# A change to a kernel

A Trainium2 kernel in raw Bass. Each change is traced through the code before it is run; then its result is given, and at the end why.

## The inputs

From the reference program:

~~~python
kernel_name = 'mk_adj_ffn_d2_adj_r2_249f7d'
~~~

The reference program's inputs, by name, type and shape:

~~~text
x: float32 [2048, 128]
adj: float32 [2048, 2048]
L0_gnn_gat_W: float32 [3, 128, 128]
L0_gnn_gat_a: float32 [3, 256, 1]
L0_gnn_edge_Wih: float32 [384, 128]
L0_gnn_edge_Whh: float32 [384, 128]
L0_gnn_edge_bih: float32 [384]
L0_gnn_edge_bhh: float32 [384]
L0_gnn_node_Wih: float32 [384, 128]
L0_gnn_node_Whh: float32 [384, 128]
L0_gnn_node_bih: float32 [384]
L0_gnn_node_bhh: float32 [384]
L0_ffn_W_fx: float32 [512, 128]
L0_ffn_b_fx: float32 [512]
L0_ffn_W_x: float32 [512, 128]
L0_ffn_b_x: float32 [512]
L0_ffn_W_slice: float32 [64, 64]
L0_ffn_b_slice: float32 [64]
L0_ffn_temperature: float32 [1, 8, 1, 1]
L0_ffn_hy_in_w: float32 [1168, 512]
L0_ffn_hy_conv_w: float32 [640, 3]
L0_ffn_hy_conv_b: float32 [640]
L0_ffn_hy_dt_bias: float32 [8]
L0_ffn_hy_A_log: float32 [8]
L0_ffn_hy_D: float32 [8]
L0_ffn_hy_fcD_w: float32 [8, 512]
L0_ffn_hy_norm_w: float32 [512]
L0_ffn_hy_out_w: float32 [512, 512]
L0_ffn_out_w: float32 [128, 512]
L0_ffn_out_b: float32 [128]
L1_gnn_H_v: float32 [128, 1]
L1_ffn_gamma: float32 [128]
L1_ffn_beta: float32 [128]
L1_ffn_Wr: float32 [128, 8]
L1_ffn_br: float32 [8]
L1_ffn_W1: float32 [8, 128, 256]
L1_ffn_b1: float32 [8, 256]
L1_ffn_W2: float32 [8, 256, 128]
L1_ffn_b2: float32 [8, 128]
~~~

## The kernel

This version passes the check below. Parts that the changes do not touch are left out, as marked.

~~~python
from contextlib import ExitStack
import numpy as np
import concourse.bass as bass
from concourse import mybir
ALU = mybir.AluOpType
ACT = mybir.ActivationFunctionType
AX = mybir.AxisListType
F32 = mybir.dt.float32
BF16 = mybir.dt.bfloat16
U8 = mybir.dt.uint8
P = 128
N = 2048
D = 128
NT = N // P
CH = 512
NC = N // CH
TC = CH // P
HEADS = 3
NS = 2 * HEADS
# ... lines 20 to 26 left out
SLOPES = 8
G = 64
DI = 512
CB = DI // P
EXPERTS = 8
# ... lines 32 to 37 left out
HY_DVE = numbered("bias_cols", "inv_temp", "slice_w", "slice_b1", "slice_b2", "slice_b", "snorm_eps", "snorm_inv", "tok_w", "snorm_n",
# ... lines 39 to 47 left out
def graph_block(nc: bass.Bass, a: dict, out: bass.AP):
    ctx = ExitStack()
    with ctx:
        def sb(name, shape, dt=F32):
            return ctx.enter_context(nc.sbuf_tensor(name, shape, dt))
        def sem(name):
            return ctx.enter_context(nc.semaphore(name))
        ps = ctx.enter_context(nc.psum_tensor("ps", [P, 8, CH], F32))
        ident = sb("ident", [P, P])
        noteye = sb("noteye", [P, P])
        eps_col = sb("eps_col", [P, 1])
        xr = sb("xr", [P, NT, D])
        hrow = sb("hrow", [P, NT, D])
        hT = sb("hT", [P, N])
        nsT = sb("nsT", [P, N])
        hW = sb("hW", [P, NT, HEADS * D])
        eb = sb("eb", [P, NS, N])
# ... lines 65 to 78 left out
        mv = sb("mv", [P, NT * 2])[:, :].rearrange("p (t s) -> p t s", t=NT)
        std = sb("std", [P, NT])[:, :]
        rstd = sb("rstd", [P, NT])[:, :]
        gatWT = sb("gatWT", [P, HEADS * D])[:, :]
        gatA = sb("gatA", [P, NS])[:, :].rearrange("p (s h) -> p s h", s=2)
        wa = sb("wa", [P, NS])[:, :]
        WT = [sb(f"WT{k}", [P, 3 * D])[:, :] for k in range(4)]
        gb = sb("gb", [P, 12])[:, :].rearrange("p (k g) -> p k g", k=4)
        gbs = sb("gbs", [P, 6])[:, :].rearrange("p (k g) -> p k g", k=2)
        diag = sb("diag", [P, NT])[:, :]
# ... lines 89 to 92 left out
        aT = [ring[:, s, :] for s in range(3)]
# ... lines 94 to 105 left out
        uu = [piece5(NT * NS).rearrange("p (t q) -> p t q", t=NT) for _ in range(4)]
        gr, gz = ([ring[:, 3, (2 * u + k) * CH:(2 * u + k + 1) * CH] for u in range(2)] for k in range(2))
        gts = [[ring[:, slot, u * CH:(u + 1) * CH] for u in range(2)] for slot in (4, 2)]
        swT = eb[:, 0:CB, :]
        sw = [ring[:, t % 4, (t // 4) * CH:(t // 4 + 1) * CH] for t in range(8)]
# ... lines 111 to 114 left out
        wx = cut_h(SLOPES * D).rearrange("p (h d) -> p h d", h=SLOPES)
        wsT = cut_h(G)
# ... lines 117 to 122 left out
        bx_cols = cut5(SLOPES * P).rearrange("p (h m) -> p h m", h=SLOPES)
# ... lines 124 to 128 left out
        bsl, bx, temp = cut5(G), cut5(SLOPES), cut5(SLOPES)
# ... lines 130 to 133 left out
        mx8 = [cut5(SLOPES) for _ in range(4)]
        rs8 = [cut5(SLOPES) for _ in range(4)]
# ... lines 136 to 152 left out
        cutp = cutter(pat[:, 0, :], N)
        zz, z1, y1, ysq = (cutp(CB * G).rearrange("p (k g) -> p k g", k=CB) for _ in range(4))
        bd = cutp(CB * P).rearrange("p (m r) -> p m r", m=CB)
# ... lines 156 to 161 stand in the diff
        wr, hv, gamma, beta = cute(EXPERTS), cute(1), cute(1), cute(1)
        b1 = cute(EXPERTS * HC).rearrange("p (e c) -> p e c", e=EXPERTS)
        b2, br, prio = cute(D), cute(EXPERTS), cute(EXPERTS)
        hid = pat[:, :, 0:2 * CH].rearrange("p u (c n) -> p u c n", c=HC)
# ... lines 166 to 170 left out
        ld_x = [sem(f"ld_x{q}") for q in range(NC)]
        ld_c, ld_gat, ld_gru = sem("ld_c"), sem("ld_gat"), sem("ld_gru")
        aT_in = [sem(f"aT_in{s}") for s in range(3)]
        dve_seq, u_sb = sem("dve_seq"), sem("u_sb")
# ... lines 175 to 182 stand in the diff
        aT_diag, neg_mm, neg_ok = sem("aT_diag"), sem("neg_mm"), sem("neg_ok")
        masks_ok, aT_used, masks_used, ns_sb, mres_sb = sem("masks_ok"), sem("aT_used"), sem("masks_used"), sem("ns_sb"), sem("mres_sb")
        bc_mm, bc_sb, eb_ok = sem("bc_mm"), sem("bc_sb"), sem("eb_ok")
        gru_mm, gru_r, gru_z, gru_t, gru_n, gru_out = (
            sem("gru_" + s) for s in ("mm", "r", "z", "t", "n", "out"))
        gbs_ok = sem("gbs_ok")
        row_in = [sem("row_in0"), sem("row_in1")]
        row_free, picked, s_ready, z_ready, p_ready = (
            sem(s) for s in ("row_free", "picked", "s_ready", "z_ready", "p_ready"))
        prep = sem("prep")
        e_copied, tp_ready, tp_out, mm_done, es_acc = (
            sem(s) for s in ("e_copied", "tp_ready", "tp_out", "mm_done", "es_acc"))
        rd_ok = sem("rd_ok")
        es_tp, es_T = sem("es_tp"), sem("es_T")
        x1_tp, x1_ok = sem("x1_tp"), sem("x1_ok")
        ld_slice, ld_hy = sem("ld_slice"), sem("ld_hy")
        hy_pe, hy_dve, hy_act = sem("hy_pe"), sem("hy_dve"), sem("hy_act")
# ... lines 200 to 206 stand in the diff
        g_prod, g_mask, g_min, g_score, g_exp, g_tp, g_out, g_mm, g_den, x3_ok = (
            sem("g_" + x) for x in ("prod", "mask", "min", "score", "exp", "tp", "out", "mm", "den", "x3_ok"))
        r_mm, r_dlt, r_exp, r_w, r_tp, r_wT, b2_mm, b2_ok = (
            sem(x) for x in ("r_mm", "r_dlt", "r_exp", "r_w", "r_tp", "r_wT", "b2_mm", "b2_ok"))
        up_mm, gelu_ok, down_mm, acc_ok = sem("up_mm"), sem("gelu_ok"), sem("down_mm"), sem("acc_ok")
# ... lines 212 to 214 left out
        MOE_LOADS = ((wr, "Wr"), (hv, "hv"), (gamma, "gamma"), (beta, "beta"), (b1, "b1"), (b2[0:EXPERTS, :], "b2"),
                     (br, "br"), (prio, "prio"))
        loop_waits = sem("loop_waits")
# ... lines 218 to 221 left out
        def _(sp):
            for q in range(NC):
                sp.dma_start(xr[:, q * TC:(q + 1) * TC, :],
                             a["x"][q * CH:(q + 1) * CH, :].rearrange("(t p) d -> p t d", p=P)).then_inc(ld_x[q], 16)
# ... lines 226 to 240 stand in the diff
                    sp.dma_start(gb, a["gru_b"]).then_inc(ld_gru, 16)
                    sp.dma_start(diag, a["diag"]).then_inc(ld_gru, 16)
            def rows(t, u, i):
                reached(sp, p_ready, 3 * (t - 1))
# ... lines 245 to 251 left out
            sp.wait_ge(es_T, NT)
            for to, name in ((wx[0:64, :, :], "wx"), (wsT[0:64, :], "wsT"), (bx[0:64, :], "bx"), (bsl, "b_slice"),
                             (temp, "temp")):
                sp.dma_start(to, a[name]).then_inc(ld_slice, 16)
            for to, name in HY_LOADS:
                sp.dma_start(to, a[name]).then_inc(ld_hy, 16)
            def rows2(t, u, i):
                reached(sp, g_prod, t - 1)
                reached(sp, g_mask, t - 1)
                sp.dma_start(arow[:, u, :], a["adj_t"][t, :, :] if isinstance(t, int) else
# ... lines 262 to 268 stand in the diff
                reached(sp, down_mm, 4 * (e - 1))
                for to, name in ((wexp[u][0], "W1"), (wexp[u][1], "W2")):
                    src = a[name][e] if isinstance(e, int) else a[name][bass.ds(e, 1)].rearrange(
                        "a p n -> (a p) n" if name == "W1" else "a p c n -> (a p) c n")
                    sp.dma_start(to, src).then_inc(ld_exp[u], 16)
# ... lines 274 to 281 left out
            for q in range(NC):
                sp.wait_ge(acc_ok, NC * (EXPERTS - 1) + q + 1)
                sp.dma_start(out[q * CH:(q + 1) * CH, :].rearrange("(t p) d -> p t d", p=P),
                             xr[:, q * TC:(q + 1) * TC, :]).then_inc(out_stored, 16)
            sp.wait_ge(out_stored, 16 * NC)
# ... lines 287 to 308 stand in the diff
                act.activation(mres[0:96, g * CH:(g + 1) * CH], ps[0:96, 4 + g, :], ACT.Copy).then_inc(mres_sb, 1)
                act.activation(nsT[:, g * CH:(g + 1) * CH], ps[:, g, :], ACT.Copy).then_inc(ns_sb, 1)
            for n in range(NS * NC):
                act.wait_ge(bc_mm, n + 1)
                act.activation(eb[:, n // NC, (n % NC) * CH:(n % NC + 1) * CH], ps[:, n % 4, :], ACT.Copy,
                               scale=-1.0).then_inc(bc_sb, 1)
# ... lines 315 to 324 left out
            def gru(n):
                act.wait_ge(gbs_ok, 1)
                gt = gts[n]
                for q in range(NC):
                    u, c = q % 2, n * NC + q
                    b = GRU_BANK(q)
                    act.wait_ge(gru_mm, 4 * c + 1)
                    if q >= 2:
                        act.wait_ge(gru_out, c - 1)
                    act.activation(gr[u], ps[:, b, :], ACT.Sigmoid, bias=gbs[:, n, 0:1]).then_inc(gru_r, 1)
                    act.wait_ge(gru_mm, 4 * c + 2)
                    act.activation(gz[u], ps[:, b + 1, :], ACT.Sigmoid, bias=gbs[:, n, 1:2]).then_inc(gru_z, 1)
                    act.wait_ge(gru_t, c + 1)
                    act.activation(gt[u], gt[u], ACT.Tanh, bias=gb[:, 2 * n, 2:3]).then_inc(gru_n, 1)
                    if n == 0 and q in (0, 1):
                        exps(0, q + 1)
# ... lines 341 to 349 left out
            def es_out(t, u):
                act.wait_ge(es_tp, t + 1)
                waited(act)
                act.activation(esT[:, bass.ds(t * P, P)], ps[:, 6 + u, 0:P], ACT.Copy,
                               scale=1.0 / HEADS).then_inc(es_T, 1)
# ... lines 355 to 361 left out
            steps(0, first=True)
            with act.Fori(1, NT // 2 - 1) as i:
                steps(i)
            steps(NT // 2 - 1, last=True)
# ... lines 366 to 372 stand in the diff
                               ACT.Copy).then_inc(sw_T, 1)
            for t in range(NT):
                act.wait_ge(lg_sub, t + 1)
                act.activation(sw[t % 8], sw[t % 8], ACT.Exp).then_inc(lg_exp, 1)
# ... lines 377 to 380 left out
            def hyd(name, ins):
                ins.then_inc(hy_act, 1)
                act.wait_ge(hy_act, HY_ACT[name])
            act.wait_ge(ld_hy, 16 * len(HY_LOADS))
            hyd("rate", act.activation(rate, alog, ACT.Exp))
            act.wait_ge(hy_dve, HY_DVE["dt_nabs"])
# ... lines 387 to 411 left out
            def g_evac(i, kk):
                k = 4 * i + kk
                for b in range(4):
# ... lines 415 to 417 left out
                    act.activation(pat[:, kk % 2, b * CH:(b + 1) * CH], ps[:, b, :], ACT.Copy).then_inc(g_out, 1)
            def g_steps(i, last=False):
                for kk in range(4):
# ... lines 421 to 433 stand in the diff
                for q in range(NC):
                    st = 8 * i + 4 * v + q
                    if not (first and st < 2):
                        act.wait_ge(down_mm, st - 1)
                    for c in range(HC):
                        act.wait_ge(up_mm, HC * st + c + 1)
                        waited(act)
                        act.activation(hid[:, q % 2, c, :], ps[:, 2 * (q % 2) + c, :], ACT.Gelu,
                                       bias=b1[:, 2 * i + v, c:c + 1] if isinstance(i, int) else
                                       b1[:, bass.ds(2 * i + v, 1), c]).then_inc(gelu_ok, 1)
            def router_T(g):
                act.wait_ge(r_tp, g + 1)
                act.activation(wT[:, g * CH:(g + 1) * CH], ps[0:EXPERTS, 6 + g % 2, :], ACT.Copy).then_inc(r_wT, 1)
# ... lines 447 to 458 left out
        def _(dve):
            count = [0]
            def link(ins):
                count[0] += 1
                ins.then_inc(dve_seq, 1)
                dve.wait_ge(dve_seq, count[0])
            def stats(t):
                dve.bn_stats(st6[:, t, :], xr[:, t, :]).then_inc(ln_bn, 1)
            def aggregate(n, ts):
                dve.wait_ge(ln_bn, n * NT + ts[-1] + 1)
                for t in ts:
                    ins = dve.bn_aggr(mv[:, t, :], st6[:, t, :])
# ... lines 471 to 496 stand in the diff
                dve.tensor_copy(parts[:, 1, :, 32 * c:32 * c + HEADS], src[:, :, swap[0]])
# ... lines 498 to 504 stand in the diff
                link(part(1, uu[1]))
                link(dve.tensor_tensor(uu[2], uu[1], parts[:, 0, :, 32:32 + NS], ALU.subtract))
                part(2, uu[2]).then_inc(parts_ok, 1)
            def masks_of(j):
                if j >= 3:
                    dve.wait_ge(masks_used, j - 2)
# ... lines 511 to 524 stand in the diff
            dve.tensor_copy(any_neg[:, :], ps[0:1, 6, 0:1]).then_inc(neg_ok, 1)
            def leaky(q):
                dve.wait_ge(bc_sb, NC * (q + 1))
                dve.scalar_tensor_tensor(eb[:, q, :], eb[:, q, :], GAT_ALPHA, eb[:, q, :],
                                         ALU.mult, ALU.min).then_inc(eb_ok, 1)
            for q in range(HEADS):
# ... lines 531 to 560 stand in the diff
                blk = arow[:, u, bass.ds(t * P, P)]
                dve.tensor_tensor(blk, blk, noteye[:, :], ALU.mult).then_inc(row_free, 1)
# ... lines 563 to 567 left out
            def score(i, kk, negatives):
                h, s, k = kk % 3, kk % RING, 6 * i + kk
                reached(dve, tp_ready, 4 * (k - 5))
                if negatives:
                    dve.tensor_copy(ring[:, s, :], eb[:, h, :]).then_inc(e_copied, 1)
# ... lines 573 to 603 left out
            def attention(negatives):
# ... lines 605 to 608 left out
                dve.wait_ge(gru_out, NC)
# ... lines 610 to 614 left out
            dve.wait_ge(eb_ok, HEADS)
            before = count[0]
            negative = dve.value_load(any_neg[0:1, 0:1], min_val=0, max_val=N * N)
            with dve.If(negative > 0):
                for q in range(HEADS, NS):
                    leaky(q)
                dve.wait_ge(eb_ok, NS)
                attention(True)
# ... lines 623 to 649 stand in the diff
            hyd("slice_b2", dve.tensor_tensor(by_head(b_slice), by_head(b_slice), spread(temp), ALU.mult))
            link(dve.memset(b_rows, 0.0))
            dve.memset(ones16[:, :], 1.0)
            rest = b_slice
            for n in range(3):
                link(dve.tensor_copy(b_part, rest))
                ins = dve.tensor_copy(b_rows[32 * n:32 * n + 1, :], b_part[32 * n:32 * n + 1, :])
                if n < 2:
# ... lines 658 to 686 stand in the diff
            hyd("snorm_eps", dve.tensor_scalar(rsn, snorm, 1e-5, None, ALU.add))
            hyd("snorm_inv", dve.reciprocal(rsn, rsn))
# ... lines 689 to 695 left out
            dve.wait_ge(hy_pe, HY_PE["tokens"])
# ... lines 697 to 736 left out
            cols = lambda v: v.unsqueeze(2).broadcast_to([P, CB, G])
# ... lines 738 to 751 left out
            for q in range(NC):
# ... lines 753 to 759 left out
                ts = range(q * TC, (q + 1) * TC)
# ... lines 761 to 778 left out
            def g_combine(i, kk):
# ... lines 780 to 784 left out
                dve.reciprocal(rden[:, s:s + 1], rden[:, s:s + 1]).then_inc(g_den, 1)
# ... lines 786 to 788 left out
                dve.scalar_tensor_tensor(x, ps[:, 4 + kk % 2, 0:D], rden[:, s:s + 1], x,
                                         ALU.mult, ALU.add).then_inc(x3_ok, 1)
# ... lines 791 to 793 left out
            def g_steps(i, first=False, last=False):
                for kk in range(4):
                    if not (last and kk + 3 >= 4):
# ... lines 797 to 802 stand in the diff
            with dve.Fori(1, NT // 4 - 1) as i:
# ... lines 804 to 815 stand in the diff
                link(dve.tensor_tensor(top, route, by_node(v), ALU.is_equal))
                link(dve.tensor_tensor(top, top, by_expert(prio), ALU.mult))
                link(dve.tensor_reduce(ky, top, AX.X, ALU.max))
                link(dve.tensor_tensor(hot, top, by_node(ky), ALU.is_equal))
                if hot is hot1:
                    link(dve.scalar_tensor_tensor(route, hot, -FAR, route, ALU.mult, ALU.add))
            dve.tensor_tensor(v2, v2, v1, ALU.subtract).then_inc(r_dlt, 1)
# ... lines 823 to 906 left out
        @block.tensor
        def _(pe):
# ... lines 909 to 940 stand in the diff
                    if m == 0:
                        pe.wait_ge(parts_ok, 1)
                    for g in range(NC):
                        cols = slice(g * CH, (g + 1) * CH)
                        pe.matmul(ps[0:96, 4 + g, :], parts[:, 0, m, :], masks[:, m % 3, 0, cols],
                                  start=(m == 0), stop=False)
                        ins = pe.matmul(ps[0:96, 4 + g, :], parts[:, 1, m, :], masks[:, m % 3, 1, cols],
                                        start=False, stop=(m == NT - 1))
                    ins.then_inc(masks_used, 1)
# ... lines 950 to 955 stand in the diff
                    pe.wait_ge(bc_sb, n - 3)
                pe.matmul(ps[:, n % 4, :], sel[0:96, n // NC, :], mres[0:96, g * CH:(g + 1) * CH],
# ... lines 958 to 965 left out
            def gru(n, srcT):
                for q in range(NC):
                    cols = slice(q * CH, (q + 1) * CH)
                    b = GRU_BANK(q)
                    c = n * NC + q
                    if n == 0:
                        if q == 0:
                            pe.wait_ge(ld_gru, 96)
                            pe.wait_ge(hw_sb, NT)
                            pe.wait_ge(neg_ok, 2)
                        if q == 1:
                            pe.wait_ge(bc_sb, NS * NC)
                    if n == 1 and q == 0:
                        pe.wait_ge(es_T, NT)
                    if q >= 2:
                        pe.wait_ge(gru_z, c - 1)
                        pe.wait_ge(gru_t, c - 1)
                    for gate in range(2):
                        w = slice(gate * D, (gate + 1) * D)
                        pe.matmul(ps[:, b + gate, :], WT[2 * n][:, w], srcT[:, cols], start=True, stop=False)
                        pe.matmul(ps[:, b + gate, :], WT[2 * n + 1][:, w], hT[:, cols],
# ... lines 987 to 993 stand in the diff
                s, k = kk % RING, 6 * i + kk
                pe.wait_ge(p_ready, k + 1)
# ... lines 996 to 1020 left out
            pe.wait_ge(gru_t, NC)
            pe.wait_ge(gru_z, NC)
            turn(0, 0)
            steps(0, first=True)
            with pe.Fori(1, NT // 2 - 1) as i:
                steps(i)
# ... lines 1027 to 1049 stand in the diff
                    pe.wait_ge(hy_dve, HY_DVE["slice_b"])
                if t % TC == 0:
                    pe.wait_ge(ln_hT, NC + t // TC + 1)
                if t >= 2:
                    pe.wait_ge(lg_sub, t - 1)
                pe.matmul(ps[:, 4 + t % 2, :], ones16[0:96, :], b_rows[0:96, :], start=True, stop=False)
                pe.matmul(ps[:, 4 + t % 2, :], hT[:, t * P:(t + 1) * P], w_slice, start=False, stop=True).then_inc(lg_mm, 1)
            def gather(t):
                pe.wait_ge(sw_ok, t + 1)
                if t == 0:
                    pe.wait_ge(ln_hT, 2 * NC)
# ... lines 1061 to 1161 left out
                ins.then_inc(g_mm, 1)
            def g_steps(i, last=False):
                for kk in range(4):
# ... lines 1165 to 1181 stand in the diff
                    ins = pe.transpose(ps[0:EXPERTS, 6 + g % 2, (t % TC) * P:(t % TC + 1) * P], wfull[:, t, :], ident[:, :])
                ins.then_inc(r_tp, 1)
            def second_bias(g):
# ... lines 1185 to 1190 left out
            def up(i, v, q, first=False):
                st = 8 * i + 4 * v + q
                if q == 0:
                    pe.wait_ge(ld_exp[v], 32 * (i + 1))
                for c in range(HC):
                    if not (first and st < 2):
                        pe.wait_ge(gelu_ok, HC * (st - 2) + c + 1)
                    pe.matmul(ps[:, 2 * (q % 2) + c, :], wexp[v][0][:, c * P:(c + 1) * P], hT[:, q * CH:(q + 1) * CH],
                              start=True, stop=True).then_inc(up_mm, 1)
            def down(i, v, q, first=False):
                v, i, q = (v, i, q) if q >= 0 else (1 - v, i - (1 - v), q + NC)
                st = 8 * i + 4 * v + q
                pe.wait_ge(gelu_ok, HC * (st + 1))
                if first and st < 2:
                    pe.wait_ge(r_w, 1)
                else:
                    pe.wait_ge(acc_ok, st - 1)
                for j in range(TC):
                    for c in range(HC):
                        ins = pe.matmul(ps[:, 4 + q % 2, j * P:(j + 1) * P], hid[:, q % 2, c, j * P:(j + 1) * P],
                                        wexp[v][1][:, c, :], start=(c == 0), stop=(c == HC - 1))
                ins.then_inc(down_mm, 1)
# ... lines 1213 to 1224 stand in the diff
            router_turn(2)
            router_turn(3)
            second_bias(0)
# ... lines 1228 to 1232 left out
            with pe.Fori(2, EXPERTS // 2) as i:
                expert(i, 0)
                expert(i, 1)
# ... lines 1236 to 1243 stand in the diff
    adj = i["adj"]
    T = lambda w: c(w.T)
    o = {"x": c(i["x"]), "adjT": c(adj.T), "adj_t": c(adj.reshape(NT, P, N)),
         "diag": c(np.diagonal(adj).reshape(NT, P).T)}
# ... lines 1248 to 1259 left out
    gru = ("L0_gnn_edge_", "L0_gnn_node_")
# ... lines 1261 to 1264 left out
    cols = lambda v: c(v.reshape(-1, P).T)
# ... lines 1266 to 1318 left out
~~~

## The check

Each version is built for the chip and then run in the instruction-level simulator with its race detector on. The run must end, and the outputs must be finite and agree with the reference within bounds. A version can fail by a data race, a semaphore race, a deadlock, NaN or inf, wrong values, a read of memory that it has not written, or a refusal by the build. The simulator fills memory that was never written with NaN and refuses most reads of bytes that still belong to an earlier tile.

## Change 1, to the kernel above

~~~diff
--- before.py
+++ after.py
@@ -156,6 +156,7 @@
         rms = cutp(G)
         val = pat[:, 1, 0:CB * D].rearrange("p (m d) -> p m d", m=CB)
         sbn = eb[:, 0, :]
+        xrow = eb[:, 3, :].rearrange("p (t d) -> p t d", t=NT)
         hv_cols = nsT[:, 0:D]
         cute = cutter(nsT[:, D:N], N - D)
         wexp = [(cute(HID), cute(HC * D).rearrange("p (c d) -> p c d", c=HC)) for _ in range(2)]
@@ -175,8 +176,6 @@
         out_stored = sem("out_stored")
         ln_bn, ln_stats, ln_std, ln_rstd, ln_row, ln_tp, ln_hT = (
             sem("ln_" + s) for s in ("bn", "stats", "std", "rstd", "row", "tp", "hT"))
-        LN_PARTS = (NC, 1, NC, 1)
-        LN_BEFORE = (0, NC, NC + 1, 2 * NC + 1)
         aggregated = [0]
         wa_mm, wa_sb, u_mm, parts_ok = sem("wa_mm"), sem("wa_sb"), sem("u_mm"), sem("parts_ok")
         hw_mm, hw_sb = sem("hw_mm"), sem("hw_sb")
@@ -200,7 +199,7 @@
         lg_mm, lg_max, lg_sub, lg_exp, lg_sum, sw_ok, sw_sum, sw_tp, sw_T, x2_mm, x2_ok, outb_ok = (
             sem(x) for x in ("lg_mm", "lg_max", "lg_sub", "lg_exp", "lg_sum", "sw_ok", "sw_sum", "sw_tp", "sw_T",
                              "x2_mm", "x2_ok", "outb_ok"))
-        ones_ok = sem("ones_ok")
+        ones_ok, lg_total = sem("ones_ok"), sem("lg_total")
         ld_moe, ld_exp = sem("ld_moe"), [sem("ld_exp0"), sem("ld_exp1")]
         hv_ok, sc_mm, sc_ok = sem("hv_ok"), sem("sc_mm"), sem("sc_ok")
         row2_in = [sem(f"row2_in{u}") for u in range(2)]
@@ -226,15 +225,20 @@
                 if q == 0:
                     sp.dma_start(ident[:, :], a["ident"]).then_inc(ld_c, 16)
                     sp.dma_start(noteye[:, :], a["noteye"]).then_inc(ld_c, 16)
-            sp.dma_start(gatWT, a["gat_WT"]).then_inc(ld_gat, 16)
-            sp.dma_start(gatA, a["gat_a"]).then_inc(ld_gat, 16)
+                if q == 1:
+                    sp.dma_start(aT[0], a["adjT"][0:P, :]).then_inc(aT_in[0], 16)
+                if q == 2:
+                    sp.dma_start(gatWT, a["gat_WT"]).then_inc(ld_gat, 16)
+                    sp.dma_start(gatA, a["gat_a"]).then_inc(ld_gat, 16)
+            sp.dma_start(aT[1], a["adjT"][P:2 * P, :]).then_inc(aT_in[1], 16)
             sp.dma_start(gatW, a["gat_W"]).then_inc(ld_gat, 16)
             sp.dma_start(sel[0:96, :, :], a["sel"]).then_inc(ld_gat, 16)
             for j in range(NT):
                 if j >= 3:
                     sp.wait_ge(aT_used, j - 2)
                     sp.wait_ge(masks_ok, j - 2)
-                sp.dma_start(aT[j % 3], a["adjT"][j * P:(j + 1) * P, :]).then_inc(aT_in[j % 3], 16)
+                if j >= 2:
+                    sp.dma_start(aT[j % 3], a["adjT"][j * P:(j + 1) * P, :]).then_inc(aT_in[j % 3], 16)
                 if j == 2:
                     for k in range(4):
                         sp.dma_start(WT[k], a["gru_WT"][k]).then_inc(ld_gru, 16)
@@ -262,7 +266,7 @@
                              a["adj_t"][bass.ds(t, 1), :, :].rearrange("a p n -> (a p) n")).then_inc(row2_in[u], 16)
             rows2(0, 0, 0)
             rows2(1, 1, 0)
-            sp.wait_ge(x1_tp, NT)
+            sp.wait_ge(x1_tp, NC)
             for to, name in MOE_LOADS:
                 sp.dma_start(to, a[name]).then_inc(ld_moe, 16)
             def expert(e, u):
@@ -287,22 +291,19 @@
         @block.scalar
         def _(act):
             def norm_std(n, q):
-                cols = slice(q * TC, (q + 1) * TC) if LN_PARTS[n] == NC else slice(0, NT)
-                act.wait_ge(ln_stats, LN_BEFORE[n] + q + 1)
+                cols = slice(q * TC, (q + 1) * TC)
+                act.wait_ge(ln_stats, n * NC + q + 1)
                 act.activation(std[:, cols], mv[:, cols, 1], ACT.Sqrt, bias=eps_col[:, 0:1]).then_inc(ln_std, 1)
+            def norm_out(n, q, bank):
+                act.wait_ge(ln_tp, n * NC + q + 1)
+                scaled = {"scale": gamma, "bias": beta} if n == 3 else {}
+                act.activation(hT[:, q * CH:(q + 1) * CH], ps[:, bank, :], ACT.Identity if n == 3 else ACT.Copy,
+                               **scaled).then_inc(ln_hT, 1)
             def norm_T(n, banks):
-                if n == 3:
-                    act.wait_ge(ld_moe, 16 * len(MOE_LOADS))
-                for g in range(NC):
-                    if g < LN_PARTS[n]:
-                        norm_std(n, g)
-                    act.wait_ge(ln_tp, n * NC + g + 1)
-                    if n == 3:
-                        act.activation(hT[:, g * CH:(g + 1) * CH], ps[:, banks[g], :], ACT.Identity,
-                                       scale=gamma, bias=beta).then_inc(ln_hT, 1)
-                        continue
-                    act.activation(hT[:, g * CH:(g + 1) * CH], ps[:, banks[g], :], ACT.Copy).then_inc(ln_hT, 1)
-            norm_T(0, (0, 1, 2, 3))
+                for q in range(NC):
+                    norm_std(n, q)
+                    norm_out(n, q, banks[q])
+            norm_T(0, (4, 5, 6, 7))
             act.wait_ge(aT_used, NT)
             act.wait_ge(masks_used, NT)
             for g in range(NC):
@@ -366,7 +367,10 @@
             es_out(NT - 2, 0)
             es_out(NT - 1, 1)
             gru(1)
-            norm_T(1, (0, 1, 2, 3))
+            for q in range(NC):
+                norm_std(1, q)
+            for q in range(NC):
+                norm_out(1, q, q)
             def sw_out(t):
                 act.wait_ge(sw_tp, t + 1)
                 act.activation(swT[:, :, t * P:(t + 1) * P], ps[:, t % 2, :].rearrange("p (m n) -> p m n", m=CB),
@@ -421,13 +425,20 @@
                     g_evac(i, kk)
                     if not (last and kk + 2 >= 4):
                         g_exps(i, kk + 2)
+                    if last and kk == 1:
+                        for q in range(NC - 1):
+                            norm_std(3, q)
             g_exps(0, 0)
             g_exps(0, 1)
             g_steps(0)
             with act.Fori(1, NT // 4 - 1) as i:
                 g_steps(i)
             g_steps(NT // 4 - 1, last=True)
-            norm_T(3, (4, 5, 6, 7))
+            act.wait_ge(ld_moe, 16 * len(MOE_LOADS))
+            for q in range(NC - 1):
+                norm_out(3, q, 6 + q % 2)
+            norm_std(3, NC - 1)
+            norm_out(3, NC - 1, 6 + (NC - 1) % 2)
             act.wait_ge(r_dlt, 1)
             act.activation(ew, v2, ACT.Exp).then_inc(r_exp, 1)
             def gelus(i, v, first=False):
@@ -471,26 +482,34 @@
                 ins.then_inc(ln_stats, 1)
             def finish(n, q):
                 cols = slice(q * TC, (q + 1) * TC)
-                dve.wait_ge(ln_std, LN_BEFORE[n] + (q + 1 if LN_PARTS[n] == NC else 1))
+                dve.wait_ge(ln_std, n * NC + q + 1)
                 dve.reciprocal(rstd[:, cols], std[:, cols]).then_inc(ln_rstd, 1)
                 dve.wait_ge(ln_rstd, n * NC + q + 1)
                 for t in range(q * TC, (q + 1) * TC):
-                    dve.tensor_scalar(hrow[:, t, :], xr[:, t, :], mv[:, t, 0:1], rstd[:, t:t + 1],
+                    dve.tensor_scalar((hrow if n < 3 else xrow)[:, t, :], xr[:, t, :], mv[:, t, 0:1], rstd[:, t:t + 1],
                                       ALU.subtract, ALU.mult).then_inc(ln_row, 1)
-            def norm_by_chunk(n, chunk_ready):
-                for q in range(NC):
-                    chunk_ready(q)
-                    ts = range(q * TC, (q + 1) * TC)
-                    for t in ts:
-                        stats(t)
-                    aggregate(n, ts)
-                    finish(n, q)
+            def chunk(q):
+                return range(q * TC, (q + 1) * TC)
+            def without_diagonal(j):
+                dve.wait_ge(aT_in[j % 3], 16 * (j // 3 + 1))
+                blk = aT[j % 3][:, j * P:(j + 1) * P]
+                dve.tensor_tensor(blk, blk, noteye[:, :], ALU.mult).then_inc(aT_diag, 1)
             dve.memset(eps_col[:, :], EPS)
             link(dve.memset(parts, 0.0))
-            norm_by_chunk(0, lambda q: dve.wait_ge(ld_x[q], 16))
+            for q in range(NC + 1):
+                if q < NC:
+                    dve.wait_ge(ld_x[q], 16)
+                    for t in chunk(q):
+                        stats(t)
+                    aggregate(0, chunk(q))
+                if q >= 1:
+                    finish(0, q - 1)
+                if q == 2:
+                    dve.wait_ge(ld_c, 32)
+                    without_diagonal(0)
             dve.memset(n_one[:, :], 1.0)
             dve.wait_ge(wa_mm, 1)
-            dve.tensor_copy(wa, ps[:, 7, 0:NS]).then_inc(wa_sb, 1)
+            dve.tensor_copy(wa, ps[:, 4, 0:NS]).then_inc(wa_sb, 1)
             swap = (slice(HEADS, NS), slice(0, HEADS))
             def part(c, src):
                 dve.tensor_copy(parts[:, 0, :, 32 * c:32 * c + NS], src)
@@ -498,7 +517,7 @@
                 return dve.tensor_copy(parts[:, 1, :, 32 * c + HEADS:32 * c + NS], src[:, :, swap[1]])
             def split():
                 dve.wait_ge(u_mm, 1)
-                dve.tensor_copy(uu[0], ps[:, 6, 0:NT * NS].rearrange("p (t q) -> p t q", t=NT)).then_inc(u_sb, 1)
+                dve.tensor_copy(uu[0], ps[:, 5, 0:NT * NS].rearrange("p (t q) -> p t q", t=NT)).then_inc(u_sb, 1)
                 dve.wait_ge(u_sb, 1)
                 link(part(0, uu[0]))
                 link(dve.tensor_tensor(uu[1], uu[0], parts[:, 0, :, 0:NS], ALU.subtract))
@@ -511,14 +530,15 @@
                 dve.tensor_scalar(masks[:, j % 3, 0, :], aT[j % 3], 0.0, None, ALU.is_gt)
                 dve.tensor_scalar(masks[:, j % 3, 1, :], aT[j % 3], 0.0, 0.0, ALU.is_lt, ALU.add,
                                   accum_out=n_neg[:, j:j + 1]).then_inc(masks_ok, 1)
+            without_diagonal(1)
             for j in range(NT):
-                dve.wait_ge(aT_in[j % 3], 16 * (j // 3 + 1))
-                blk = aT[j % 3][:, j * P:(j + 1) * P]
-                dve.tensor_tensor(blk, blk, noteye[:, :], ALU.mult).then_inc(aT_diag, 1)
                 dve.wait_ge(aT_diag, j + 1)
                 masks_of(j)
-                if j == 1:
+                if j == 0:
+                    without_diagonal(2)
                     split()
+                elif j + 2 < NT:
+                    without_diagonal(j + 2)
             dve.wait_ge(masks_ok, NT)
             dve.tensor_reduce(n_neg1[:, :], n_neg[:, :], AX.X, ALU.add).then_inc(neg_ok, 1)
             dve.wait_ge(neg_mm, 1)
@@ -531,30 +551,32 @@
                 leaky(q)
             dve.wait_ge(ld_gru, 96)
             dve.tensor_tensor(gbs, gb[:, 0:4:2, :], gb[:, 1:4:2, :], ALU.add).then_inc(gbs_ok, 1)
+            def gru_start(n, q):
+                gt, u, c, b = gts[n], q % 2, n * NC + q, GRU_BANK(q)
+                dve.wait_ge(gru_r, c + 1)
+                dve.wait_ge(gru_mm, 4 * c + 3)
+                link(dve.scalar_tensor_tensor(gt[u], ps[:, b + 2, :], gb[:, 2 * n + 1, 2:3], gr[u],
+                                              ALU.add, ALU.mult))
+                dve.wait_ge(gru_mm, 4 * c + 4)
+                dve.tensor_tensor(gt[u], gt[u], ps[:, b + 3, :], ALU.add).then_inc(gru_t, 1)
+            def gru_end(n, q):
+                gt, u, c = gts[n], q % 2, n * NC + q
+                cols = slice(q * CH, (q + 1) * CH)
+                dve.wait_ge(gru_n, c + 1)
+                dve.wait_ge(gru_z, c + 1)
+                link(dve.tensor_tensor(gr[u], hT[:, cols], gt[u], ALU.subtract))
+                link(dve.tensor_tensor(gr[u], gr[u], gz[u], ALU.mult))
+                if n == 0:
+                    dve.tensor_tensor(nsT[:, cols], gr[u], gt[u], ALU.add).then_inc(gru_out, 1)
+                else:
+                    link(dve.tensor_tensor(gr[u], gr[u], gt[u], ALU.add))
+                    dve.tensor_tensor(nsT[:, cols], nsT[:, cols], gr[u], ALU.add).then_inc(gru_out, 1)
             def gru(n):
-                gt = gts[n]
                 for q in range(NC + 1):
                     if q < NC:
-                        u, c = q % 2, n * NC + q
-                        b = GRU_BANK(q)
-                        dve.wait_ge(gru_r, c + 1)
-                        dve.wait_ge(gru_mm, 4 * c + 3)
-                        link(dve.scalar_tensor_tensor(gt[u], ps[:, b + 2, :], gb[:, 2 * n + 1, 2:3], gr[u],
-                                                      ALU.add, ALU.mult))
-                        dve.wait_ge(gru_mm, 4 * c + 4)
-                        dve.tensor_tensor(gt[u], gt[u], ps[:, b + 3, :], ALU.add).then_inc(gru_t, 1)
+                        gru_start(n, q)
                     if q >= 1:
-                        u, c = (q - 1) % 2, n * NC + q - 1
-                        cols = slice((q - 1) * CH, q * CH)
-                        dve.wait_ge(gru_n, c + 1)
-                        dve.wait_ge(gru_z, c + 1)
-                        link(dve.tensor_tensor(gr[u], hT[:, cols], gt[u], ALU.subtract))
-                        link(dve.tensor_tensor(gr[u], gr[u], gz[u], ALU.mult))
-                        if n == 0:
-                            dve.tensor_tensor(nsT[:, cols], gr[u], gt[u], ALU.add).then_inc(gru_out, 1)
-                        else:
-                            link(dve.tensor_tensor(gr[u], gr[u], gt[u], ALU.add))
-                            dve.tensor_tensor(nsT[:, cols], nsT[:, cols], gr[u], ALU.add).then_inc(gru_out, 1)
+                        gru_end(n, q - 1)
             def tile_prep(i, u, negatives):
                 t = 2 * i + u
                 dve.wait_ge(row_in[u], 16 * (i + 1))
@@ -623,27 +645,37 @@
             count[0] = before
             with dve.Else():
                 attention(False)
-            gru(1)
-            for t in range(NT):
-                q = t // TC
-                dve.wait_ge(x1_tp, (q + 1) * TC)
-                dve.scalar_tensor_tensor(xr[:, t, :], ps[:, X1_BANK(q), (t % TC) * P:(t % TC + 1) * P],
-                                         diag[:, t:t + 1], xr[:, t, :], ALU.mult, ALU.add).then_inc(x1_ok, 1)
-                if t % TC == TC - 1:
-                    dve.wait_ge(x1_ok, t + 1)
-                    for r in range(t - TC + 1, t + 1):
-                        stats(r)
             def hyd(name, ins):
                 ins.then_inc(hy_dve, 1)
                 dve.wait_ge(hy_dve, HY_DVE[name])
-            dve.wait_ge(ld_slice, 80)
-            hyd("bias_cols", dve.tensor_copy(bx_cols[0:64, :, :], bx[0:64, :].unsqueeze(2).broadcast_to([64, SLOPES, P])))
-            hyd("inv_temp", dve.tensor_scalar(temp, temp, 1e-6, None, ALU.max))
-            link(dve.reciprocal(temp, temp))
+            def first_residual(q):
+                dve.wait_ge(x1_tp, q + 1)
+                for t in chunk(q):
+                    dve.scalar_tensor_tensor(xr[:, t, :], ps[:, GRU_BANK(q) + 3, (t % TC) * P:(t % TC + 1) * P],
+                                             diag[:, t:t + 1], xr[:, t, :], ALU.mult, ALU.add).then_inc(x1_ok, 1)
+                dve.wait_ge(x1_ok, (q + 1) * TC)
+                for t in chunk(q):
+                    stats(t)
+                aggregate(1, chunk(q))
+            for q in range(NC + 1):
+                if q >= 1:
+                    gru_end(1, q - 1)
+                if q < NC:
+                    gru_start(1, q)
+                    if q >= 1:
+                        first_residual(q - 1)
+                if q == NC - 2:
+                    dve.wait_ge(ld_slice, 80)
+                    hyd("bias_cols", dve.tensor_copy(bx_cols[0:64, :, :],
+                                                     bx[0:64, :].unsqueeze(2).broadcast_to([64, SLOPES, P])))
+                    hyd("inv_temp", dve.tensor_scalar(temp, temp, 1e-6, None, ALU.max))
+                    link(dve.reciprocal(temp, temp))
             by_head = lambda v: v.rearrange("p (h g) -> p h g", h=SLOPES)
             spread = lambda v: v.unsqueeze(2).broadcast_to([P, SLOPES, G])
             dve.wait_ge(hy_pe, HY_PE["slice_w"])
             hyd("slice_w", dve.tensor_tensor(by_head(w_slice), by_head(ps[:, 4, :]), spread(temp), ALU.mult))
+            first_residual(NC - 1)
+            finish(1, 0)
             dve.wait_ge(hy_pe, HY_PE["slice_b"])
             hyd("slice_b1", dve.tensor_tensor(by_head(b_slice), by_head(ps[:, 5, :]),
                                               bsl.unsqueeze(1).broadcast_to([P, SLOPES, G]), ALU.add))
@@ -658,29 +690,26 @@
                     link(dve.tensor_tensor(b_rest[n], rest, b_part, ALU.subtract))
                     rest = b_rest[n]
             hyd("slice_b", ins)
-            aggregate(1, range(NT))
-            for q in range(NC):
+            for q in range(1, NC):
                 finish(1, q)
             dve.memset(ones, 1.0).then_inc(ones_ok, 1)
-            def slice_in(t):
-                dve.wait_ge(lg_mm, t + 1)
-                if t >= 8:
-                    dve.wait_ge(sw_tp, t - 7)
-                    dve.wait_ge(sw_sum, t - 7)
-                lg = by_head(ps[:, 4 + t % 2, :])
-                dve.tensor_reduce(mx8[t % 4], lg, AX.X, ALU.max).then_inc(lg_max, 1)
-                dve.wait_ge(lg_max, t + 1)
-                dve.tensor_tensor(by_head(sw[t % 8]), lg, spread(mx8[t % 4]), ALU.subtract).then_inc(lg_sub, 1)
-            def slice_out(t):
-                dve.wait_ge(lg_exp, t + 1)
-                link(dve.tensor_reduce(rs8[t % 4], by_head(sw[t % 8]), AX.X, ALU.add))
-                dve.reciprocal(rs8[t % 4], rs8[t % 4]).then_inc(lg_sum, 1)
-            for t in range(NT):
-                slice_in(t)
+            for t in range(NT + 2):
+                if t < NT:
+                    dve.wait_ge(lg_mm, t + 1)
+                    lg = by_head(ps[:, 4 + t % 2, :])
+                    dve.tensor_reduce(mx8[t % 4], lg, AX.X, ALU.max).then_inc(lg_max, 1)
                 if t >= 2:
-                    slice_out(t - 2)
-            slice_out(NT - 2)
-            slice_out(NT - 1)
+                    dve.wait_ge(lg_exp, t - 1)
+                    dve.tensor_reduce(rs8[(t - 2) % 4], by_head(sw[(t - 2) % 8]), AX.X, ALU.add).then_inc(lg_total, 1)
+                if t < NT:
+                    if t >= 8:
+                        dve.wait_ge(sw_tp, t - 7)
+                        dve.wait_ge(sw_sum, t - 7)
+                    dve.wait_ge(lg_max, t + 1)
+                    dve.tensor_tensor(by_head(sw[t % 8]), lg, spread(mx8[t % 4]), ALU.subtract).then_inc(lg_sub, 1)
+                if t >= 2:
+                    dve.wait_ge(lg_total, t - 1)
+                    dve.reciprocal(rs8[(t - 2) % 4], rs8[(t - 2) % 4]).then_inc(lg_sum, 1)
             dve.wait_ge(ld_hy, 16 * len(HY_LOADS))
             dve.wait_ge(hy_pe, HY_PE["snorm"])
             snorm = ps[:, 7, :]
@@ -797,6 +826,14 @@
                         g_scores(i, kk + 3)
                     if not (first and kk < 1):
                         g_combine(i, kk - 1)
+                    if last and kk == 0:
+                        for q in range(NC - 1):
+                            aggregate(3, chunk(q))
+                    if last and kk == 2:
+                        finish(3, 0)
+                        finish(3, 1)
+                    if last and kk == 3:
+                        finish(3, 2)
             for kk in range(3):
                 g_scores(0, kk)
             g_steps(0, first=True)
@@ -804,12 +841,11 @@
                 g_steps(i)
             g_steps(NT // 4 - 1, last=True)
             g_combine(NT // 4 - 1, 3)
-            aggregate(3, range(NT))
-            for q in range(NC):
-                finish(3, q)
+            aggregate(3, chunk(NC - 1))
+            finish(3, NC - 1)
             by_node = lambda v: v.unsqueeze(2).broadcast_to([P, NT, EXPERTS])
             by_expert = lambda v: v.unsqueeze(1).broadcast_to([P, NT, EXPERTS])
-            dve.wait_ge(r_mm, 1)
+            dve.wait_ge(r_mm, NC)
             link(dve.tensor_tensor(route, ps[:, 4, 0:NT * EXPERTS].rearrange("p (t e) -> p t e", t=NT), by_expert(br), ALU.add))
             for v, hot in ((v1, hot1), (v2, hot2)):
                 link(dve.tensor_reduce(v, route, AX.X, ALU.max))
@@ -909,32 +945,39 @@
             def norm_turn(n, q, bank):
                 for t in range(q * TC, (q + 1) * TC):
                     pe.wait_ge(ln_row, n * NT + t + 1)
-                    ins = pe.transpose(ps[:, bank, (t % TC) * P:(t % TC + 1) * P], hrow[:, t, :], ident[:, :])
+                    ins = pe.transpose(ps[:, bank, (t % TC) * P:(t % TC + 1) * P], (hrow if n < 3 else xrow)[:, t, :], ident[:, :])
                 ins.then_inc(ln_tp, 1)
             def norm_T(n, banks):
                 for q in range(NC):
                     norm_turn(n, q, banks[q])
             pe.wait_ge(ld_c, 32)
-            norm_T(0, (0, 1, 2, 3))
-            pe.wait_ge(ld_gat, 64)
+            def neighbour_sums(j):
+                pe.wait_ge(aT_diag, j + 1)
+                pe.wait_ge(ln_row, j + 1)
+                for g in range(NC):
+                    cols = slice(g * CH, (g + 1) * CH)
+                    ins = pe.matmul(ps[:, g, :], hrow[:, j, :], aT[j % 3][:, cols],
+                                    start=(j == 0), stop=(j == NT - 1))
+                ins.then_inc(aT_used, 1)
+            norm_turn(0, 0, 4)
+            norm_turn(0, 1, 5)
+            neighbour_sums(0)
+            norm_turn(0, 2, 6)
+            norm_turn(0, 3, 7)
+            pe.wait_ge(ld_gat, 32)
+            pe.wait_ge(ln_hT, 1)
             for h in range(HEADS):
-                ins = pe.matmul(ps[:, 7, h:NS:HEADS], gatWT[:, h * D:(h + 1) * D], gatA[:, :, h], start=True, stop=True)
+                ins = pe.matmul(ps[:, 4, h:NS:HEADS], gatWT[:, h * D:(h + 1) * D], gatA[:, :, h], start=True, stop=True)
             ins.then_inc(wa_mm, 1)
             pe.wait_ge(wa_sb, 1)
             pe.wait_ge(ln_hT, NC)
             for t in range(NT):
-                ins = pe.matmul(ps[:, 6, t * NS:(t + 1) * NS], hT[:, t * P:(t + 1) * P], wa, start=True, stop=True)
+                ins = pe.matmul(ps[:, 5, t * NS:(t + 1) * NS], hT[:, t * P:(t + 1) * P], wa, start=True, stop=True)
             ins.then_inc(u_mm, 1)
-            for j in range(NT + 2):
+            neighbour_sums(1)
+            for j in range(2, NT + 2):
                 if j < NT:
-                    pe.wait_ge(aT_diag, j + 1)
-                    if j == 0:
-                        pe.wait_ge(ln_hT, NC)
-                    for g in range(NC):
-                        cols = slice(g * CH, (g + 1) * CH)
-                        ins = pe.matmul(ps[:, g, :], hrow[:, j, :], aT[j % 3][:, cols],
-                                        start=(j == 0), stop=(j == NT - 1))
-                    ins.then_inc(aT_used, 1)
+                    neighbour_sums(j)
                 if j >= 2:
                     m = j - 2
                     pe.wait_ge(masks_ok, m + 1)
@@ -950,6 +993,7 @@
             for n in range(NS * NC):
                 g = n % NC
                 if n < NC:
+                    pe.wait_ge(ld_gat, 64)
                     pe.wait_ge(mres_sb, g + 1)
                     pe.wait_ge(ns_sb, g + 1)
                 else:
@@ -987,7 +1031,29 @@
                                   start=False, stop=True).then_inc(gru_mm, 1)
                     w = slice(2 * D, 3 * D)
                     pe.matmul(ps[:, b + 2, :], WT[2 * n + 1][:, w], hT[:, cols], start=True, stop=True).then_inc(gru_mm, 1)
+                    if n == 1 and q >= 2:
+                        pe.wait_ge(x1_ok, (q - 1) * TC)
                     pe.matmul(ps[:, b + 3, :], WT[2 * n][:, w], srcT[:, cols], start=True, stop=True).then_inc(gru_mm, 1)
+                    if n == 1 and q >= 1:
+                        if q == NC - 1:
+                            slice_weights()
+                        rows_turn(q - 1)
+            def rows_turn(q):
+                pe.wait_ge(gru_out, NC + q + 1)
+                for t in range(q * TC, (q + 1) * TC):
+                    ins = pe.transpose(ps[:, GRU_BANK(q) + 3, (t % TC) * P:(t % TC + 1) * P],
+                                       nsT[:, t * P:(t + 1) * P], ident[:, :])
+                ins.then_inc(x1_tp, 1)
+            def slice_weights():
+                pe.wait_ge(ld_slice, 80)
+                pe.wait_ge(gru_z, 2 * NC - 1)
+                for h in range(SLOPES):
+                    ins = pe.matmul(ps[:, 4, h * G:(h + 1) * G], wx[0:64, h, :], wsT[0:64, :], start=True, stop=True)
+                ins.then_inc(hy_pe, 1)
+                pe.wait_ge(hy_dve, HY_DVE["bias_cols"])
+                for h in range(SLOPES):
+                    ins = pe.matmul(ps[:, 5, h * G:(h + 1) * G], bx_cols[0:64, h, :], wsT[0:64, :], start=True, stop=True)
+                ins.then_inc(hy_pe, 1)
             gru(0, nsT)
             def turn(i, kk):
                 kk, i = (kk, i) if kk < 6 else (kk - 6, i + 1)
@@ -1027,23 +1093,7 @@
             steps(NT // 2 - 1, last=True)
             es_turn(NT - 1, 1)
             gru(1, esT)
-            for t in range(NT):
-                q = t // TC
-                if t % TC == 0:
-                    pe.wait_ge(gru_out, NC + q + 1)
-                    if q == 0:
-                        pe.wait_ge(gru_t, 2 * NC)
-                        pe.wait_ge(gru_z, 2 * NC)
-                pe.transpose(ps[:, X1_BANK(q), (t % TC) * P:(t % TC + 1) * P], nsT[:, t * P:(t + 1) * P],
-                             ident[:, :]).then_inc(x1_tp, 1)
-            pe.wait_ge(ld_slice, 80)
-            for h in range(SLOPES):
-                ins = pe.matmul(ps[:, 4, h * G:(h + 1) * G], wx[0:64, h, :], wsT[0:64, :], start=True, stop=True)
-            ins.then_inc(hy_pe, 1)
-            pe.wait_ge(hy_dve, HY_DVE["bias_cols"])
-            for h in range(SLOPES):
-                ins = pe.matmul(ps[:, 5, h * G:(h + 1) * G], bx_cols[0:64, h, :], wsT[0:64, :], start=True, stop=True)
-            ins.then_inc(hy_pe, 1)
+            rows_turn(NC - 1)
             norm_T(1, (0, 1, 2, 3))
             def logits(t):
                 if t == 0:
@@ -1165,17 +1215,20 @@
                     if not (last and kk + 1 >= 4):
                         g_turn(i, kk + 1)
                     g_attend(i, kk)
+                    if last and kk == 2:
+                        norm_turn(3, 0, 6)
+                        norm_turn(3, 1, 7)
             g_turn(0, 0)
             g_steps(0)
             with pe.Fori(1, NT // 4 - 1) as i:
                 g_steps(i)
             g_steps(NT // 4 - 1, last=True)
-            norm_T(3, (4, 5, 6, 7))
-            for t in range(NT):
-                if t % TC == 0:
-                    pe.wait_ge(ln_hT, 3 * NC + t // TC + 1)
-                ins = pe.matmul(ps[:, 4, t * EXPERTS:(t + 1) * EXPERTS], hT[:, t * P:(t + 1) * P], wr, start=True, stop=True)
-            ins.then_inc(r_mm, 1)
+            def router_logits(q):
+                pe.wait_ge(ln_hT, 3 * NC + q + 1)
+                for t in range(q * TC, (q + 1) * TC):
+                    ins = pe.matmul(ps[:, 4, t * EXPERTS:(t + 1) * EXPERTS], hT[:, t * P:(t + 1) * P], wr,
+                                    start=True, stop=True)
+                ins.then_inc(r_mm, 1)
             def router_turn(g):
                 reached(pe, r_wT, g - 1)
                 for t in range(g * TC, (g + 1) * TC):
@@ -1213,12 +1266,20 @@
             def expert(i, v, first=False):
                 for q in range(NC):
                     up(i, v, q, first)
-                    if first and v == 0 and q < 2:
-                        if q == 1:
-                            down(i, v, 0, first)
-                        continue
                     down(i, v, q - 1, first)
-            expert(0, 0, first=True)
+            pe.wait_ge(ln_hT, 3 * NC + 1)
+            norm_turn(3, 2, 6)
+            router_logits(0)
+            router_logits(1)
+            up(0, 0, 0, first=True)
+            up(0, 0, 1, first=True)
+            router_logits(2)
+            norm_turn(3, 3, 7)
+            router_logits(3)
+            for q in range(2, NC):
+                down(0, 0, q - 2, first=True)
+                up(0, 0, q, first=True)
+            down(0, 0, 2, first=True)
             router_turn(0)
             router_turn(1)
             expert(0, 1, first=True)
@@ -1236,8 +1297,6 @@
             down(EXPERTS // 2 - 1, 1, NC - 1)
 def GRU_BANK(q):
     return 4 if q % 2 == 0 else 0
-def X1_BANK(q):
-    return q
 def lay_out(inputs):
     c = np.ascontiguousarray
     i = {k: np.asarray(v) for k, v in inputs.items()}
~~~

### Trace

1. The hunks in order:
 - `xrow` names `eb[:, 3, :]`. `LN_PARTS` and `LN_BEFORE` go, and `lg_total` is added.
 - SP interleaves `aT[0]`, `gatWT`, `gatA` among the x loads, then issues `aT[1]`, `gatW`, `sel`. The `j` loop loads from 2. The MoE wait becomes `x1_tp` NC.
 - ACT splits `norm_T` into `norm_std` and `norm_out`. Norm 0 uses banks 4-7, and norm 3 uses banks 6 and 7.
 - DVE pipelines norm 0, adds `without_diagonal`, and reads `wa` from bank 4 and `uu` from bank 5.
 - DVE splits `gru` into start and end, adds `first_residual`, reorders the slice loop, and does part of norm 3 inside the last `g_steps`. `r_mm` is waited at NC.
 - PE gets `neighbour_sums`, a wait `ld_gat` 32 with 64 later, `rows_turn`, `slice_weights` inside gru(1), and `router_logits` around the first expert.

2. Is the aT ring still safe? Slots 0 and 1 are loaded up front and have no earlier occupant in the printed lines. Load 3 enters slot 0 after `aT_used` 1 and `masks_ok` 1. Load 15 enters slot 0 after 13 and 13, so tile 12 is finished. Each `aT_in[s]` has one DMA in flight at a time, and the DVE waits at 16, 32 and so on. The ring holds.

3. Can the mask loop deadlock? DVE j=0 does masks 0, diagonal 2 and `split()`. `split()` waits `u_mm`, which PE issues before `neighbour_sums(1)`; PE reaches it after `wa_sb`, which DVE increments earlier. At j=3, `masks_of(3)` needs `masks_used` 1. PE gives that in trip j=2 after `aT_diag` 3 and `parts_ok`, both from DVE j=0. `without_diagonal(5)` needs load 5, hence `aT_used` 3 and `masks_ok` 3, both available. At j=13, `without_diagonal(15)` needs `aT_used` 13, which is `neighbour_sums(12)`, needing `aT_diag` 13. No cycle appears.

4. Do the norm 0 banks collide? The turns write 4, 5, 6, 7 and the sums write 0-3. The `wa` matmul into bank 4 follows `ln_hT` 1, after ACT has read that bank. The `u` matmul into bank 5 follows `ln_hT` NC. Mask matmul m=0 into banks 4-7 follows `parts_ok`, after DVE has read bank 5. `neighbour_sums(0)` reads `hrow[:, 0, :]` after `ln_row` 1. These close.

5. What can satisfy `pe.wait_ge(ld_gat, 32)`? The increments are:
 - `sp.dma_start(gatWT, a["gat_WT"]).then_inc(ld_gat, 16)`
 - `sp.dma_start(gatA, a["gat_a"]).then_inc(ld_gat, 16)`
 - `sp.dma_start(gatW, a["gat_W"]).then_inc(ld_gat, 16)`
 - `sp.dma_start(sel[0:96, :, :], a["sel"]).then_inc(ld_gat, 16)`

 Between the second and third stand only the x load for q=3 and the `aT[1]` load. SP executes no wait there; its first wait is at j=3. All four can be in flight together, with a final total of 64.

6. Does issue order on SP save it? The Trainium skill's DMA page says completion is not FIFO per issuing engine: up to 16 SDMA engines each post their +1 independently. It also says that with two DMAs sharing a semaphore, a later one's increments can fill the count. For example, `gatWT` may give 16, `gatA` 12 and `gatW` 4. The value is 32 with part of `gatA` not landed. `sel` on 96 partitions can contribute likewise.

7. Does another wait order the `gatA` data before the `wa` matmul? Just before it PE waits `ld_c` 32, `ln_row` and `aT_diag` values, and `ln_hT` 1. `ln_row` 16 depends on `ld_x[3]`, issued after `gatA`. None of them holds back `gatW` or `sel`. The old wait at 64 was the full total, which only all four can form; the new wait at 32 is a partial count. The wait at 32 alone therefore does not order the `wa` matmul's read of `gatWT` and `gatA`.

8. Do the other counted waits have this form? `ld_c` 32, `ld_gru` 96, `ld_slice` 80 and the restored `ld_gat` 64 are full totals. `ld_x`, `aT_in` and `row_in` are per slot. Only the 32 is a partial count over DMAs in flight.

9. Does gru(1) hang? DVE q=1 runs end(0), start(1), `first_residual(0)`, which needs `x1_tp` 1 from `rows_turn(0)` after PE q=1. PE q=2 waits `x1_ok` 4 before bank 7, and that comes from the same residual. DVE q=2 start(2) follows it. PE q=3 waits `x1_ok` 8, from `first_residual(1)`, then `slice_weights`, whose `bias_cols` DVE gives in q=2 and whose `gru_z` 7 covers banks 4 and 5. `rows_turn(3)` writes bank 3 after `gru_out` 8. Order is consistent.

10. Do the norm counts agree? `aggregate` increments `ln_stats` once per call: 4 for n=0, 4 for n=1, so n=2 starts at 8 and n=3 at 12. `n * NC + q + 1` matches.

11. Does the slice loop hold? At t=2 DVE waits `lg_exp` 1, from `lg_sub` 1 at t=0. `sw[0]` is reused at t=8 after `sw_tp` 1 and `sw_sum` 1. The reciprocal waits `lg_total` t-1. At t=16 and 17 only the tail runs. This closes.

12. Do the norm 3 early turns hold? `finish(3, 0)` and `finish(3, 1)` at kk=2 need stds that ACT gives after kk=1. Banks 6 and 7 and `eb[:, 3, :]` against the attention phase rest on lines left out, so nothing is charged there. PE takes `norm_turn(3, 2, 6)` after `ln_hT` 13, and `norm_turn(3, 3, 7)` after `router_logits(2)` has waited 15. Both banks are evacuated.

13. Weighing: the reordered pipelines trace through. The `ld_gat` wait at 32, over four DMAs totalling 64, is a partial count, likely an ambiguous wait, and comes early. The forecast is a semaphore race at that wait.

Verdict before the run: it fails with a semaphore race (chance of passing: 6 in 100).

### Result

The version passed the check.

## Why change 1 passed

A near version failed with a data race:

~~~text
RaceCondition: Single-core race (core 0)
WRITE(hrow) without proper synchronization with prior op READ(hrow) which is PE instruction #2701, but this WRITE is only synchronized with PE instructions through #2684.
Prior Instruction I-5898 :  PE Matmult wait:S[g_x3_ok]>=13 out=[dt.float32@ps_set+2048:[[4096, 128], [1, 128]]] in=[dt.float32@hrow_set:[[2048, 128], [1, 128]], dt.float32@pat_set:[[4096, 128], [1, 128]]] start_tensor_calc=True stop_tensor_calc=False tile_size=(128, 128) tile_position=(0, 0) 
[cut]
~~~

From that version to this one (the hunks that bear on the fault; 6 others are left out):

~~~diff
--- before.py
+++ after.py
@@ -157,4 +157,5 @@
         val = pat[:, 1, 0:CB * D].rearrange("p (m d) -> p m d", m=CB)
         sbn = eb[:, 0, :]
+        xrow = eb[:, 3, :].rearrange("p (t d) -> p t d", t=NT)
         hv_cols = nsT[:, 0:D]
         cute = cutter(nsT[:, D:N], N - D)
@@ -484,5 +487,5 @@
                 dve.wait_ge(ln_rstd, n * NC + q + 1)
                 for t in range(q * TC, (q + 1) * TC):
-                    dve.tensor_scalar(hrow[:, t, :], xr[:, t, :], mv[:, t, 0:1], rstd[:, t:t + 1],
+                    dve.tensor_scalar((hrow if n < 3 else xrow)[:, t, :], xr[:, t, :], mv[:, t, 0:1], rstd[:, t:t + 1],
                                       ALU.subtract, ALU.mult).then_inc(ln_row, 1)
             def chunk(q):
@@ -943,5 +946,5 @@
                 for t in range(q * TC, (q + 1) * TC):
                     pe.wait_ge(ln_row, n * NT + t + 1)
-                    ins = pe.transpose(ps[:, bank, (t % TC) * P:(t % TC + 1) * P], hrow[:, t, :], ident[:, :])
+                    ins = pe.transpose(ps[:, bank, (t % TC) * P:(t % TC + 1) * P], (hrow if n < 3 else xrow)[:, t, :], ident[:, :])
                 ins.then_inc(ln_tp, 1)
             def norm_T(n, banks):
~~~

The easiest place to break is norm 3, which now runs inside the last `g_steps`. DVE issues `finish(3, 0)` and `finish(3, 1)` at kk 2, and `finish(3, 2)` at kk 3. By kk 2 it has only run `g_combine(i, 1)`, so the attention matmuls of the last steps may still be running.

The near version wrote those rows into `hrow`. Its message names a WRITE(hrow) not ordered after PE #2701. That is a Matmult waiting on `g_x3_ok` >= 13, which reads `hrow` and `pat` and writes at `ps` +2048, bank 4. Likely it belongs to step 14 (last i, kk 2), and the write is likely from the first early `finish`.

This version writes `(hrow if n < 3 else xrow)[:, t, :]`, and `norm_turn` transposes from the same choice. `xrow` is `eb[:, 3, :]`, so the early rows miss what attention reads. The last chunk comes after `g_combine(NT // 4 - 1, 3)`. The rule, that a write must be ordered after an earlier read of the same bytes, comes from the message.

`swT` covers `eb[:, 3, :]` too. Its last readers are in lines left out; the run reported no conflict. Bank 4 is closed in print: `finish(3, 2)` follows `g_combine(i, 2)`, and PE takes those rows in `norm_turn(3, 2, 6)` before `router_logits(0)`.

The trace in hindsight. Step 13 turned `pe.wait_ge(ld_gat, 32)` into a nearly certain checker fault. The arithmetic of steps 5 to 7 is right: four DMAs, total 64, no SP wait between them. What went unchecked was what `ld_x[3]`, issued after `gatA` and known to PE through `ln_row` 16, already proves about `gatWT` and `gatA`. The run reported nothing here, so it likely takes `gatWT` and `gatA` as landed by then.

The Trainium skill's DMA page says for the chip: completion is not FIFO per issuing engine, and a later DMA's increments can fill the count; it also says that an increment lands only after every earlier write from that SDMA engine. For `gatWT` and `gatA` the q=3 x load, issued after them over the same 16 engines and waited for through `ln_row` 16, rules that hazard out; it is not run on a chip.

Step 12 left the real risk open. It named `eb[:, 3, :]` but never asked why `xrow` exists. The printed `finish(3, 0)` at kk 2, before `g_combine(i, 2)`, and the switch away from `hrow` showed which reader was being avoided.

Step 10's figure of 12 for norm 3 assumes four `aggregate` calls in norm 2, whose lines are left out.

To carry over. When a normalisation is moved up into the tail of an attention loop, check that its output buffer is not one the remaining matmuls still read. A partial count over DMAs from one issuing engine should be judged with what the waiting engine already knows: by the skill's DMA page a later DMA's increments can fill the count, but here `ld_x[3]`, issued after the counted DMAs over the same 16 engines, had already been waited for.
